# A change to a kernel

A Trainium2 kernel in Tile. Each change is traced through the code before it is run; then its result is given, and at the end why.

## The inputs

From the reference program:

~~~python
kernel_name = 'mk_xattn_seq_d4_seqx_r4_7b808c'
~~~

The reference program's inputs, by name, type and shape:

~~~text
x: float32 [8, 256, 512]
ctx_2048: float32 [8, 256, 512]
mask_1x1xSxS2_fc1: float32 [1, 1, 256, 256]
mask_Bx1xSxS2_ff1: float32 [8, 1, 256, 256]
L0_xattn_Wqkv0: float32 [3072, 256]
L0_xattn_Wqkv1: float32 [3072, 256]
L0_xattn_Winj0: float32 [3072, 256]
L0_xattn_Winj1: float32 [3072, 256]
L0_xattn_Wo: float32 [256, 1024]
L0_xattn_bo: float32 [256]
L0_xattn_r_w_bias: float32 [16, 64]
L1_xattn_ln1_w: float32 [512]
L1_xattn_ln1_b: float32 [512]
L1_xattn_ln2_w: float32 [512]
L1_xattn_ln2_b: float32 [512]
L1_xattn_maa_x: float32 [512]
L1_xattn_maa_w: float32 [512]
L1_xattn_maa_k: float32 [512]
L1_xattn_maa_v: float32 [512]
L1_xattn_maa_r: float32 [512]
L1_xattn_maa_g: float32 [512]
L1_xattn_maa_w1: float32 [512, 160]
L1_xattn_maa_w2: float32 [5, 32, 512]
L1_xattn_time_decay: float32 [512]
L1_xattn_decay_w1: float32 [512, 64]
L1_xattn_decay_w2: float32 [64, 512]
L1_xattn_faaaa: float32 [32, 16, 1]
L1_xattn_Wr: float32 [512, 512]
L1_xattn_Wk: float32 [512, 512]
L1_xattn_Wv: float32 [512, 512]
L1_xattn_Wg: float32 [512, 512]
L1_xattn_Wo: float32 [512, 512]
L1_xattn_gn_w: float32 [512]
L1_xattn_gn_b: float32 [512]
L1_xattn_fmaa_k: float32 [512]
L1_xattn_fmaa_r: float32 [512]
L1_xattn_fWk: float32 [512, 512]
L1_xattn_fWr: float32 [512, 512]
L1_xattn_fWv: float32 [512, 512]
L2_xattn_ln1_s: float32 [512]
L2_xattn_ln1_b: float32 [512]
L2_xattn_w_qkv: float32 [512, 1536]
L2_xattn_b_qkv: float32 [1536]
L2_xattn_w_ao: float32 [512, 512]
L2_xattn_b_ao: float32 [512]
L2_xattn_ln2_s: float32 [512]
L2_xattn_ln2_b: float32 [512]
L2_xattn_w_q: float32 [512, 512]
L2_xattn_b_q: float32 [512]
L2_xattn_w_kv: float32 [512, 1024]
L2_xattn_b_kv: float32 [1024]
L2_xattn_w_co: float32 [512, 512]
L2_xattn_b_co: float32 [512]
L2_xattn_ln3_s: float32 [512]
L2_xattn_ln3_b: float32 [512]
L2_xattn_w1: float32 [512, 2048]
L2_xattn_b1: float32 [2048]
L2_xattn_w2: float32 [2048, 512]
L2_xattn_b2: float32 [512]
L3_xattn_theta_w: float32 [128, 256]
L3_xattn_theta_b: float32 [128]
L3_xattn_phi_w: float32 [128, 256]
L3_xattn_phi_b: float32 [128]
L3_xattn_g_w: float32 [128, 256]
L3_xattn_g_b: float32 [128]
L3_xattn_w_w: float32 [256, 128]
L3_xattn_w_b: float32 [256]
L3_xattn_bn_gamma: float32 [256]
L3_xattn_bn_beta: float32 [256]
L3_xattn_bn_mean: float32 [256]
L3_xattn_bn_var: float32 [256]
~~~

## The kernel

This version passes the check below. Parts that the changes do not touch are left out, as marked.

~~~python
from contextlib import ExitStack
import numpy as np
import concourse.bass as bass
import concourse.tile as tile
from concourse import mybir
from concourse._compat import with_exitstack
from concourse.masks import make_identity
F32 = mybir.dt.float32
AF = mybir.ActivationFunctionType
ALU = mybir.AluOpType
AX = mybir.AxisListType
PSUM = bass.MemoryType.PSUM
P = 128
B, S, D = 8, 256, 512
ST = S // P
CT = D // P
EPS = 1e-5
PVEC = [
    ("bo", 2), ("rwb", 8),
    ("ln1_w", 4), ("ln1_b", 4), ("ln2_w", 4), ("ln2_b", 4),
    ("maa_x", 4), ("maa_w", 4), ("maa_k", 4), ("maa_v", 4), ("maa_r", 4), ("maa_g", 4),
    ("time_decay", 4), ("faaaa", 4), ("gn_w", 4), ("gn_b", 4), ("fmaa_k", 4), ("fmaa_r", 4),
    ("a_ln_s", 4), ("a_ln_b", 4), ("c_ln_s", 4), ("c_ln_b", 4), ("m_ln_s", 4), ("m_ln_b", 4),
    ("a_bq", 4), ("a_bk", 4), ("c_bq", 4), ("c_bk", 4), ("b1", 16),
    ("theta_b", 1), ("w_b", 2), ("bn_gamma", 2), ("bn_beta", 2), ("bn_mean", 2), ("bn_var", 2),
]
NPV = sum(n for _, n in PVEC)
PCOL, _at = {}, 0
for _n, _w in PVEC:
    PCOL[_n] = _at
    _at += _w
RVEC = [("a_bv", 512), ("a_bo", 512), ("c_bv", 512), ("c_bo", 512), ("b2", 512), ("pg_b", 256)]
NRV = sum(n for _, n in RVEC)
RCOL, _at = {}, 0
for _n, _w in RVEC:
    RCOL[_n] = _at
    _at += _w
class Ctx:
    pass
def ln_stats(g, pool, xb):
    nc = g.nc
    stats = pool.tile([P, ST, 6], F32, tag="ln_stats", name="ln_stats")
    mv = pool.tile([P, ST, 2], F32, tag="ln_mv", name="ln_mv")
    rstd = pool.tile([P, ST], F32, tag="ln_rstd", name="ln_rstd")
    for st in range(ST):
        nc.vector.bn_stats(stats[:, st, :], xb[:, st, :])
        nc.vector.bn_aggr(mv[:, st, :], stats[:, st, :])
    nc.scalar.activation(rstd, mv[:, :, 1], AF.Ln, bias=g.eps)
    nc.scalar.activation(rstd, rstd, AF.Exp, scale=-0.5)
    return mv, rstd
def ln_apply(g, xb, st_, xn):
    mv, rstd = st_
    for st in range(ST):
        g.nc.vector.tensor_scalar(
            xn[:, st, :], xb[:, st, :], mv[:, st, 0:1], rstd[:, st : st + 1],
            ALU.subtract, ALU.mult,
        )
    return xn
def transposed(g, mm, xn, w_col, b_col, dst, off):
    nc = g.nc
    for c2 in range(CT // 2):
        tp = mm("ln_tp")
        for j in range(2):
            ct = 2 * c2 + j
            for st in range(ST):
                nc.tensor.transpose(
                    tp[:, j, st * P : (st + 1) * P], xn[:, st, ct * P : (ct + 1) * P], g.ident
                )
        for j in range(2):
            ct = 2 * c2 + j
            nc.scalar.activation(
                dst[:, ct, off : off + S], tp[:, j, :], AF.Identity,
                bias=g.pv(b_col, ct), scale=g.pv(w_col, ct),
            )
def rows_of(halves):
    return [halves[k // 2][:, k % 2, :] for k in range(CT)]
class Filler:
    def __init__(self):
        self.at = {}
    def put(self, slot, fn):
        self.at.setdefault(slot, []).append(fn)
    def run(self, slot):
        for fn in self.at.pop(slot, ()):
            fn()
    def until(self, slot):
        for at in sorted(k for k in self.at if k <= slot):
            self.run(at)
def stage_l0(g, pools):
    nc, tc, I = g.nc, g.tc, g.I
    X = {}
    DH, NP, L = 64, 8, D
    wp, wk, sm, ps = pools("l0w", 1), pools("l0", 2), pools("l0s", 4), g.psum("l0p")
    raw, combos, acts = {}, {}, {}
# ... lines 94 to 100 stand in the diff
    def load_w(kind, b, i, ts=(0, 1), eng=nc.sync):
        for t in ts:
            shape = [P, 4, ST, P] if kind == "qk" else [P, 2, ST, 256]
            w = g.wpool.tile(shape, F32, tag="w", name="w" + kind)
            raw.setdefault((kind, b, i), []).append(w)
            eng.dma_start(out=w, in_=I["wqk"][i, t] if kind == "qk" else I["wv"][i // 2, i % 2, t])
    load_w("qk", 0, 0, (0,))
    load_u(0, nc.scalar, nc.sync)
    load_w("qk", 0, 0, (1,), nc.scalar)
    for i in range(2):
        load_w("v", 0, i, (0,))
        load_w("v", 0, i, (1,), nc.scalar)
    load_w("qk", 0, 1)
    nc.scalar.dma_start(out=WoT, in_=I["WoT"].rearrange("(k p) o -> p k o", p=P))
    ones = wp.tile([P, P], F32, name="ones")
    nc.vector.memset(ones, 1.0 / S)
    qs, ks, vs, vd, vrs, avs, pts = {}, {}, {}, {}, {}, {}, {}
    n_ev = 0
    def evac(dst, src):
        nonlocal n_ev
        if n_ev % 2:
            nc.scalar.copy(dst, src)
        else:
            nc.vector.tensor_copy(dst, src)
        n_ev += 1
    def qk_first(b, pr, t):
        zb, u = X[b], us[b]
        pp = ps.tile([P, L], F32, tag="mm", name="qkp", bufs=4)
        for ch in range(2):
            c = slice(ch * 256, ch * 256 + 256)
            for i, src in enumerate((zb, u)):
                for k in range(ST):
                    nc.tensor.matmul(
                        pp[:, c], lhsT=raw["qk", b, pr][t][:, 2 * ch + i, k, :], rhs=src[:, k, c],
                        start=(i == 0 and k == 0), stop=(i == 1 and k == ST - 1),
                    )
        if t == 0:
            q = qs[b, pr] = wk.tile([P, L], F32, tag="q", name="q", bufs=2)
            nc.vector.tensor_scalar(q, pp, g.pv("rwb", pr), None, ALU.add)
        else:
            k_ = ks[b, pr] = wk.tile([P, L], F32, tag="k", name="k", bufs=2)
            nc.scalar.copy(k_, pp)
    def act_sums(b):
        z, u = (x.rearrange("p k (h i l) -> p i k h l", h=2, i=2) for x in (X[b], us[b]))
        t = {n: wk.tile([P, ST, 2, P], F32, tag="ts", name=f"t{n}", bufs=6) for n in (1, 3)}
        sub = lambda e, *a: tc.keep_in_program_order(e.tensor_tensor(*a, ALU.subtract))
        for e, n, x, m, y in (
            (nc.gpsimd, 1, z[:, 1], 0, z[:, 0]), (nc.gpsimd, 3, u[:, 1], 0, z[:, 1]),
            (nc.vector, 2, u[:, 1], 1, None), (nc.vector, 4, u[:, 0], 2, None),
        ):
            y = t[m] if m else y
            for k in range(ST):
                if n not in t:
                    t[n] = wk.tile([P, ST, 2, P], F32, tag="ts", name=f"t{n}", bufs=6)
                sub(e, t[n][:, k], x[:, k], y[:, k])
                yield
        def tile_(src, i):
            return lambda hf, k: src[:, k, hf * 256 + i * P : hf * 256 + (i + 1) * P]
        def sums(n):
            return lambda hf, k: t[n][:, k, hf, :]
        acts[b] = dict(enumerate(
            (tile_(X[b], 0), tile_(us[b], 0), tile_(us[b], 1), sums(4), sums(1), sums(2), sums(3)), 1
        ))
        yield
    def weight_sums(kind, b, i):
        lo, hi = raw.pop((kind, b, i))
        if kind == "qk":
            a11, a12, a21, a22 = (
                w.rearrange("p (h s) k o -> p s h (k o)", s=2)[:, s] for w in (lo, hi) for s in range(2)
            )
            shape, of = [P, 2, 256], lambda w: lambda hf, k: w[:, hf, k * P : (k + 1) * P]
        else:
            a11, a12, a21, a22 = (w[:, s] for w in (lo, hi) for s in range(2))
            shape, of = [P, ST, 256], lambda w: lambda hf, k: w[:, k, :]
        s1, s2, s3, s4 = (wk.tile(shape, F32, tag="ws", name=f"s{n}", bufs=7) for n in (1, 2, 3, 4))
        nc.gpsimd.tensor_tensor(s1, a21, a22, ALU.add)
        nc.gpsimd.tensor_tensor(s2, s1, a11, ALU.subtract)
        nc.gpsimd.tensor_tensor(s3, a11, a21, ALU.subtract)
        nc.gpsimd.tensor_tensor(s4, a12, s2, ALU.subtract)
        combos[kind, b, i] = dict(enumerate(map(of, (a11, a12, s4, a22, s1, s2, s3)), 1))
    groups = {}
    def products(kind, b, i, *ns):
        bank = ps.tile([P, 2, 256], F32, tag="mm", name="gp", bufs=4)
        w, a = combos[kind, b, i], acts[b]
        for out, n in zip((bank[:, 0], bank[:, 1]), ns):
            for hf in range(2):
                for k in range(ST):
                    if kind == "qk":
                        nc.tensor.matmul(
                            out[:, hf * P : (hf + 1) * P], lhsT=w[n](hf, k), rhs=a[n](hf, k),
                            start=k == 0, stop=k == ST - 1,
                        )
                    elif hf == i % 2:
                        nc.tensor.matmul(out, lhsT=a[n](hf, k), rhs=w[n](hf, k), start=k == 0, stop=k == ST - 1)
        return bank
    def group(kind, b, i):
        b1, b2 = products(kind, b, i, 1, 5), products(kind, b, i, 2, 6)
        s15 = wk.tile([P, 2, 256], F32, tag="s15", name="s15", bufs=1)
        nc.scalar.copy(s15, b1)
        out = blocks(kind, b, i)
        add(kind, i, out[0], b2[:, 0], s15[:, 0], True)
        u2 = wk.tile([P, 256], F32, tag="u2", name="u2", bufs=1)
        nc.vector.tensor_tensor(u2, b2[:, 1], s15[:, 0], ALU.add)
        groups[kind, b, i] = out, s15, u2
    def group2(kind, b, i):
        b3, b4 = products(kind, b, i, 7, 3), products(kind, b, i, 4)
        combos.pop((kind, b, i))
        out, s15, u2 = groups.pop((kind, b, i))
        x, y = s15[:, 0], out[3]
        nc.gpsimd.tensor_tensor(x, u2, s15[:, 1], ALU.add)
        add(kind, i, y, b3[:, 0], u2, False)
        add(kind, i, out[1], b3[:, 1], x, True)
        add(kind, i, out[2], b4[:, 0], y, False)
        add(kind, i, out[3], y, s15[:, 1], False, nc.gpsimd)
        if kind == "v":
            store_v(b, i)
    def blocks(kind, b, i):
        if kind == "qk":
            q = qs[b, i] = wk.tile([P, L], F32, tag="q", name="q", bufs=2)
            k_ = ks[b, i] = wk.tile([P, L], F32, tag="k", name="k", bufs=2)
            return [
                t.rearrange("p (h i l) -> p i h l", h=2, i=2)[:, j] for t in (q, k_) for j in range(2)
            ]
        t = vs[b, i] = wk.tile([P, 2, 512], F32, tag="vT", name="vT", bufs=1)
        return [t[:, j, o * 256 : o * 256 + 256] for o in range(2) for j in range(2)]
    def add(kind, i, out, x, y, biased, eng=nc.vector):
        if kind == "qk":
            x, y = (t if len(t.shape) == 3 else t.rearrange("p (h l) -> p h l", h=2) for t in (x, y))
        if kind == "qk" and biased:
            eng.scalar_tensor_tensor(out, x, g.pv("rwb", i), y, ALU.add, ALU.add)
# ... lines 231 to 238 stand in the diff
            for h in range(2):
                r = slice(h * DH, (h + 1) * DH)
                nc.tensor.matmul(
                    sp[:, h, :], lhsT=qs[b, pr][r, ic], rhs=ks[b, pr][r, :], start=True, stop=True
# ... lines 243 to 282 stand in the diff
        pt, vr = pts.pop((b, pr)), vrs.pop((b, pr))
        av = [ps.tile([P, 4, 32], F32, tag="mm", name="av", bufs=4) for _ in range(4)]
        for kb in range(16):
            for r in range(4):
                rows_ = slice(32 * r, 32 * r + 32)
                for h in range(2):
                    nc.tensor.matmul(
                        av[r][h * DH : (h + 1) * DH], lhsT=vr[rows_, kb, h * DH : (h + 1) * DH],
                        rhs=pt[rows_, :, h, 32 * kb : 32 * kb + 32], start=(kb == 0), stop=(kb == 15),
                    )
        t = avs[b, pr] = wk.tile([P, L], F32, tag="av_sb", name="av_sb", bufs=8)
        for r in range(4):
            evac(t.rearrange("p (i r q) -> p r i q", i=4, r=4)[:, r], av[r])
    def out_proj(b, mt):
        zb = X[b]
        op = ps.tile([P, L], F32, tag="mm", name="op", bufs=4)
        for p in range(NP):
            nc.tensor.matmul(
                op, lhsT=WoT[:, p, mt * P : (mt + 1) * P], rhs=avs[b, p],
                start=(p == 0), stop=(p == NP - 1),
            )
        nc.vector.scalar_tensor_tensor(
            zb[:, mt, :], op, g.pv("bo", mt), zb[:, mt, :], ALU.add, ALU.add
        )
    rows = {}
    def norm_sum(b):
        zb = X[b]
        rows[b] = wk.tile([P, L], F32, tag="rs", name="zs", bufs=2)
        nc.gpsimd.tensor_tensor(rows[b], zb[:, 0, :], zb[:, 1, :], ALU.add)
    def norm_mean(b):
        zb = X[b]
        mp = ps.tile([P, L], F32, tag="mm", name="mp", bufs=4)
        nc.tensor.matmul(mp, lhsT=ones, rhs=rows.pop(b), start=True, stop=True)
        sq = [wk.tile([P, L], F32, tag="rs", name="sq", bufs=2) for _ in range(ST)]
        for k in range(ST):
            nc.vector.tensor_tensor(zb[:, k, :], zb[:, k, :], mp, ALU.subtract)
            nc.gpsimd.tensor_tensor(sq[k], zb[:, k, :], zb[:, k, :], ALU.mult)
        nc.gpsimd.tensor_tensor(sq[0], sq[0], sq[1], ALU.add)
        rows[b] = sq[0]
    def norm_var(b):
        zb = X[b]
        vp = ps.tile([P, L], F32, tag="mm", name="vp", bufs=4)
        nc.tensor.matmul(vp, lhsT=ones, rhs=rows.pop(b), start=True, stop=True)
        rs = wk.tile([P, L], F32, tag="rs", name="rs", bufs=2)
        nc.scalar.activation(rs, vp, AF.Ln, bias=g.eps)
        nc.scalar.activation(rs, rs, AF.Exp, scale=-0.5)
        for k in range(ST):
            nc.gpsimd.tensor_tensor(zb[:, k, :], zb[:, k, :], rs, ALU.mult)
    def store(b):
        g.x1[b] = g.dram([P, ST, D], f"x1_{b}")
        nc.sync.dma_start(out=g.x1[b], in_=X.pop(b))
    def slot(b, pr, hf):
        return (b * NP + pr) * 2 + hf
# ... lines 336 to 349 stand in the diff
            put_group(s - 3, "qk", b, 0)
        put_group(s - (4 if b else 2.8), "v", b, 0)
        put_group(s - (2 if b else 1.4), "v", b, 1)
        for i, at in ((1, -1), (2, 0), (3, 3), (4, 5), (5, 7), (6, 9), (7, 10.6)):
            put_group(s + at, "qk", b, i)
# ... lines 355 to 361 stand in the diff
        fill.put(slot(b + 1, 2, 0) + 0.4, lambda b=b: norm_mean(b))
        fill.put(slot(b + 1, 3, 0) + 0.4, lambda b=b: norm_var(b))
        fill.put(slot(b + 1, 4, 0) + 0.4, lambda b=b: store(b))
    for n in range(12):
        fill.put(8.95 + n, g.middle.load_const)
    fill.put(24.4, g.middle.scale_consts)
    fill.put(32.4, lambda: g.middle.early(sm, ps))
    for n, at in enumerate((114, 116, 117, 119, 119, 121, 123, 124, 125, 126, 127)):
        fill.put(at + 0.6, lambda n=n: g.middle.fill.until(n - 30))
    every = [(b, pr, hf) for b in range(B) for pr in range(NP) for hf in range(2)]
    qk_first(0, 0, 0)
    qk_first(0, 0, 1)
    raw.pop(("qk", 0, 0))
    list(act_sums(0))
    fill.until(-2)
    scores(*every[0])
    exp()
    exp()
    norm()
    norm()
    fill.until(-0.5)
    turn()
    turn()
    for n, at in enumerate(every):
        more = n + 1 < len(every)
        if more:
            scores(*every[n + 1])
            exp()
        fill.until(n + 0.3)
# ... lines 391 to 398 stand in the diff
            turn()
# ... lines 400 to 406 stand in the diff
    "maa_w1": (CT, 160), "maa_w2p": (D,), "maa_w2g": (D,), "decay_w1": (CT, 64), "decay_w2": (D,),
    "s0": (B, CT, 2, 8),
    "bones": (P,), "bmean": (P,), "cmean": (P,),
    "esel": (4, P), "gsel": (4, 32),
    "bfa": (CT, P),
}
NMB, NMC = (
    sum(int(np.prod(s)) for n, s in MCONST.items() if (list(MCONST).index(n) < 5) == first)
    for first in (True, False)
)
class Middle:
    def __init__(self, tc, g, cp, wpool):
        self.tc, self.g, self.cp, self.wpool = tc, g, cp, wpool
        self.consts = self.load_consts()
    def load_const(self):
        next(self.consts, None)
    def load_consts(self):
        tc, g, cp = self.tc, self.g, self.cp
        nc, I = g.nc, g.I
        self.c, at = {}, 0
        tile_ = cp.tile([P, NMB], F32, tag="constb", name="mconstb")
        for name, shape in MCONST.items():
            if name == "s0":
                tile_, at = cp.tile([P, NMC], F32, tag="constc", name="mconstc"), 0
            n = int(np.prod(shape))
            rows = {"maa_w2g": 32, "decay_w2": 64}.get(name, P)
            v = tile_[:rows, at : at + n]
            if len(shape) == 2:
                v = v.rearrange("p (a b) -> p a b", a=shape[0])
            elif len(shape) == 4:
                v = v.rearrange("p (a b c d) -> p a b c d", a=shape[0], b=shape[1], c=shape[2])
            self.c[name] = v
            at += n
            if name in ("maa_w1", "decay_w1"):
                src = I[name].rearrange("(k p) f -> p k f", p=P)
            elif name != "bfa":
                src = I[name]
            else:
                continue
            tc.keep_in_program_order(nc.gpsimd.dma_start(out=v, in_=src))
            yield
    def scale_consts(self):
        g = self.g
        nc = g.nc
        for ct in range(CT):
            nc.vector.tensor_scalar(
                self.c["bfa"][:, ct, :], self.c["bones"], g.pv("faaaa", ct), None, ALU.mult
            )
    def early(self, sm, ps):
        self.sm, self.ps, self.wk = sm, ps, None
        self.plan()
    def run(self, pools):
        self.wk, self.sm, psums = pools("tm", 2), pools("tms", 2), ExitStack()
        self.ps = psums.enter_context(self.tc.tile_pool(name="tmp", bufs=2, space=PSUM))
        return self.loop(psums)
    def plan(self):
        g, cp, wpool = self.g, self.cp, self.wpool
        nc, I = g.nc, g.I
        HS, NG = 16, 4
        w1, w2, w2g, d1, d2, s0, bones, bmean, cmean, esel, gsel, bfa = self.c.values()
        class sm:
            tile = staticmethod(lambda *a, **k: self.sm.tile(*a, **k))
        class ps:
            tile = staticmethod(lambda *a, **k: self.ps.tile(*a, **k))
        class wk:
            @staticmethod
            def tile(shape, dt, tag, name, **k):
                if self.wk is None:
                    return wpool.tile(shape, dt, tag="w", name=name)
                return self.wk.tile(shape, dt, tag=tag, name=name, **k)
        def xn(name):
            return wk.tile([P, CT, S], F32, tag="xn", bufs=6, name=name)
        def new(tag, bufs=2):
            return wk.tile([P, CT, S], F32, tag=tag, name=tag, bufs=bufs)
        bufs = [4]
        def mm(name):
            return ps.tile([P, 2, S], F32, tag="mm", name=name, bufs=bufs[0])
        def flat(bank):
            return bank.rearrange("p j s -> p (j s)")
        t_ = {}
# ... lines 487 to 628 left out
        def out_proj(b, st):
            xb = t_["xo", b]
            op = proj_s(b, "Wo", t_["g", b], st)
            nc.vector.tensor_tensor(xb[:, st, :], xb[:, st, :], op, ALU.add)
        vbs, rss, w4s, yps = {}, {}, {}, {}
        def spread(b, ct, hf):
            v_ = t_["v", b]
            vb = vbs[b, ct, hf] = ps.tile([P, NG, 2, S], F32, tag="vb", name="vb", bufs=1)
            for j in range(2):
                for n in range(NG):
                    r = slice(32 * n, 32 * n + 32)
                    nc.tensor.matmul(
                        vb[:, n, j, 1:S], lhsT=esel[r, 2 * hf + j, :], rhs=v_[r, ct, 0 : S - 1],
                        start=True, stop=True,
                    )
        def states(b, ct, hf):
            if hf == 0:
# ... lines 646 to 654 left out
            vb = vbs.pop((b, ct, hf)).rearrange("p n j l -> p (n j) l")
            nc.vector.tensor_copy(vb[:, :, 0], s0[:, b, ct, hf])
# ... lines 657 to 659 left out
            rss[b, ct, hf] = []
            for n2 in range(2):
# ... lines 662 to 668 left out
                rss[b, ct, hf].append(rs)
        def gather(b, ct, hf):
            if hf == 0:
# ... lines 672 to 675 left out
            rs2 = rss.pop((b, ct, hf))
            for j in range(2):
                for n in range(NG):
                    nc.tensor.matmul(
                        yp[32 * n : 32 * n + 32, :], lhsT=gsel[:, 2 * hf + j, :],
                        rhs=rs2[n // 2][:, 2 * (n % 2) + j, :],
                        start=(hf == 0 and j == 0), stop=(hf == 1 and j == 1),
                    )
            if hf == 1:
# ... lines 685 to 720 left out
        def store(b):
            g.x2[b] = g.dram([P, ST, D], f"x2_{b}")
            nc.sync.dma_start(out=g.x2[b], in_=t_.pop(("xo", b)))
# ... lines 724 to 799 left out
        def at_store(i):
            pre, b = runs[i]
            to = g.x3 if pre == "a_" else g.x4
            to[b] = g.dram([P, ST, D], f"x{pre}{b}")
            nc.sync.dma_start(out=to[b], in_=t_.pop(("axo", i)))
# ... lines 805 to 807 left out
            late = cp.tile([P, NMB], F32, tag="constb", name="lconstb")
# ... lines 809 to 815 left out
            late = cp.tile([P, NMC], F32, tag="constc", name="lconstc")
# ... lines 817 to 820 left out
        def scores(i, ct):
            sps = [mm("sp") for _ in range(NH)]
# ... lines 823 to 830 left out
            for h in range(NH):
                if h % 2 == 0:
                    pes.append(wk.tile([P, 2 * ST, S], F32, tag="a", name="pe", bufs=6))
                c = ST * (h % 2)
                nc.vector.tensor_tensor(pes[-1][:, c : c + ST, :], sps[h], t_["mk", i], ALU.mult)
        def masked(i, ct):
            nmaxs = t_["nmax", i, ct] = []
            for pe in t_["pe", i, ct]:
# ... lines 839 to 841 left out
                nmax = sm.tile([P, 2 * ST], F32, tag="nmax", name="nmax", bufs=4)
                nc.vector.tensor_reduce(nmax, pe, AX.X, ALU.max, negate=True)
                nmaxs.append(nmax)
        def softmax(i, ct):
            for pe, nmax in zip(t_["pe", i, ct], t_.pop(("nmax", i, ct))):
                ssum = sm.tile([P, 2 * ST], F32, tag="ssum", name="ssum", bufs=4)
                for r in range(2 * ST):
                    nc.scalar.activation(
                        pe[:, r, :], pe[:, r, :], AF.Exp, bias=nmax[:, r : r + 1],
                        accum_out=ssum[:, r : r + 1],
                    )
                rinv = sm.tile([P, 2 * ST], F32, tag="rinv", name="rinv", bufs=4)
                nc.vector.reciprocal(rinv, ssum)
# ... lines 855 to 858 left out
        def transposes(i, ct, h2):
            pe = t_["pe", i, ct][h2]
            pt = t_["pt", i, ct, h2] = wk.tile([P, 2, ST, S], F32, tag=("r", "w4")[h2], name="pt")
            for h in range(2):
# ... lines 863 to 868 left out
                evac(pt[:, h], tp)
        def values(i, ct):
            pts = [t_.pop(("pt", i, ct, h2)) for h2 in range(2)]
            if ct == 0:
                t_["cx", i] = wk.tile([P, CT, S], F32, tag="g", name="cx")
            cx = mm("cp")[:, 0, :]
            for kt in range(ST):
                for h in range(NH):
                    col = (NH * ct + h) * HD
                    nc.tensor.matmul(
                        cx[h * HD : (h + 1) * HD, :], lhsT=t_["av", i][:, kt, col : col + HD],
                        rhs=pts[h // 2][:, h % 2, kt, :], start=(kt == 0), stop=(kt == ST - 1),
                    )
            evac(t_["cx", i][:, ct, :], cx)
# ... lines 883 to 893 left out
        after = [
            (19.5, out_proj, 0), (19.8, out_proj, 1),
# ... lines 896 to 898 left out
            ((27.2, 30.4, 28.4), cm_v, 0), ((28.5, 30.6, 28.6), cm_v, 1), ((29.6, 31.6, 29.6), store),
# ... lines 900 to 905 left out
        fill = self.fill = Filler()
        for b in range(B):
            for at, fn, *args in steps + after:
                fill.put(when(b, at), lambda b=b, fn=fn, args=args: fn(b, *args))
        A0 = 8 * B
        for i in range(len(runs)):
# ... lines 912 to 915 left out
            ):
                fill.put(A0 + CT * i + at, lambda i=i, fn=fn, args=args: fn(i, *args))
        runs.append(("m_", 0))
        for at, fn in ((-6.1, at_fetch), (-5.6, at_norm), (-4.9, at_normed), (-4.3, at_norm_T)):
            fill.put(A0 + CT * (2 * B) + at, lambda fn=fn: fn(2 * B))
        fill.put(58, at_consts)
        fill.put(70, at_consts2)
# ... lines 923 to 928 left out
        for b in range(B):
            for W, lo, hi in uses:
                spans.append((when(b, lo), when(b, hi), lambda b=b, W=W: load(b, W)))
        for pre, i, q, kv, o in (("a_", 0, "w_qkv", "w_qkv", "w_ao"), ("c_", B, "w_q", "w_kv", "w_co")):
# ... lines 933 to 935 left out
            ):
                lo, hi = A0 + CT * i + lo, A0 + CT * (i + B - 1) + hi
                spans.append((lo, hi, lambda W=pre + W, src=src, col=col: at_load(W, src, col)))
        spans.sort(key=lambda x: x[0])
        free = [-9.0, -9.0, -2.9, -0.9, 2.3]
        for lo, hi, fn in spans:
# ... lines 942 to 944 left out
            fill.put(at + 0.01, fn)
            free.append(hi)
        def loop(psums):
            every = [(b, ct, hf) for b in range(B) for ct in range(CT) for hf in range(2)]
            bufs[0] = 3
            fill.until(-0.001)
            spread(*every[0])
            for n, at in enumerate(every):
                states(*at)
                fill.until(n + 0.95)
                if n:
                    gather(*every[n - 1])
                fill.until(n + 0.99)
                if n + 1 < len(every):
                    spread(*every[n + 1])
            gather(*every[-1])
# ... lines 961 to 963 left out
            every = [(i, ct) for i in range(2 * B) for ct in range(CT)]
            scores(*every[0])
            masked(*every[0])
            softmax(*every[0])
            fill.until(A0 + 0.5)
            for n, at in enumerate(every):
                ahead = every[n + 1 : n + 2]
# ... lines 971 to 976 left out
                fill.until(A0 + n + 0.5)
                for nxt in ahead:
                    softmax(*nxt)
                values(*at)
                fill.until(A0 + n + 0.99)
            fill.until(999)
# ... lines 983 to 985 left out
def stage_mlp(g, wk, sm, ps, ln0, l3):
    load, phi_g, product, theta, y, output = l3
    nc, X = g.nc, g.X
    lns, acts, w1s, w2s, hs, groups, sums, t_ = {0: ln0}, {}, {}, {}, {}, {}, {}, {}
    def mm(name):
        return ps.tile([P, 2, S], F32, tag="mm", name=name, bufs=4)
    def norm(b):
        t_["st", b] = ln_stats(g, sm, X[b])
    def normed(b):
        xn = wk.tile([P, ST, D], F32, tag="xn", name="xn", bufs=1)
        t_["xn", b] = ln_apply(g, X[b], t_.pop(("st", b)), xn)
# ... lines 997 to 999 left out
    def bias(b):
        for st in range(ST):
            nc.gpsimd.tensor_tensor(X[b][:, st, :], X[b][:, st, :], g.rv["b2"], ALU.add)
# ... lines 1003 to 1045 left out
        return wk.tile(shape, F32, tag=tag, name=name, bufs=bufs)
# ... lines 1047 to 1101 left out
    def added(b):
# ... lines 1103 to 1106 left out
        for st in range(ST):
            nc.gpsimd.tensor_tensor(X[b][:, st, :], X[b][:, st, :], c[:, st, :], ALU.add)
    every = [(b, q) for b in range(B) for q in range(4)]
# ... lines 1110 to 1113 left out
    for n, (b, q) in enumerate(every):
        if n + 2 < len(every):
            w1_sums(*every[n + 2])
# ... lines 1117 to 1122 left out
        if n + 1 < len(every):
            first_a(*every[n + 1])
# ... lines 1125 to 1132 left out
        if n + 1 < len(every):
            first_b(*every[n + 1])
            w2_sums(*every[n + 1])
        if n + 3 == len(every):
            load(0)
        if n + 1 == len(every):
# ... lines 1139 to 1153 left out
def stage_l3(g, cp, wk, sm, ps):
    nc, X, I, out = g.nc, g.X, g.I, g.out
# ... lines 1156 to 1166 left out
        return ps.tile([P, D], F32, tag="mm", name=name, bufs=4)
    def row(name):
        return wk.tile([P, D], F32, tag="ws", name=name, bufs=13)
# ... lines 1170 to 1195 left out
        t_["mm", b] = wk.tile([P, P], F32, tag="mb", name="mm")
        nc.scalar.mul(t_["mm", b], mp[:, 0:P], 1.0 / D)
    def theta(b):
        tp = bank("thp")
        for k in range(ST):
            nc.tensor.matmul(tp, lhsT=thw[:, k, :], rhs=X[b][:, k, :], start=(k == 0), stop=(k == ST - 1))
# ... lines 1202 to 1205 left out
        nc.tensor.matmul(yp, lhsT=t_.pop(("mm", b)), rhs=t_.pop(("th", b)), start=True, stop=True)
        t_["y", b] = row("y")
        nc.scalar.copy(t_["y", b], yp)
    def output(b):
        y_ = t_.pop(("y", b))
        to = out[b].rearrange("(t p) c -> p t c", p=P)
        for t in range(ST):
# ... lines 1213 to 1215 left out
            nc.gpsimd.tensor_tensor(o, o, X[b][:, t, :], ALU.add)
            nc.sync.dma_start(out=to[:, t, :], in_=o)
    return load, phi_g, product, theta, y, output
@with_exitstack
def fused_layers(ctx: ExitStack, tc: tile.TileContext, I, out):
    nc = tc.nc
    g = Ctx()
    g.nc, g.tc, g.I, g.out = nc, tc, I, out
# ... lines 1224 to 1244 left out
    def weight(pool, src, col=0, name="w"):
        src, halves = src.rearrange("(k p) o -> p k o", p=P), []
        for i in (0, 2):
            halves.append(pool.tile([P, 2, D], F32, tag="w", name=name))
# ... lines 1249 to 1251 left out
    cp = ctx.enter_context(tc.tile_pool(name="const", bufs=1))
    g.cp = cp
    wpool = g.wpool = ctx.enter_context(tc.tile_pool(name="weights", bufs=10))
    middle = g.middle = Middle(tc, g, cp, wpool)
    every = {getattr(mybir.EngineType, n) for n in ("PE", "DVE", "Activation", "Pool")}
    with stack, tc.manual_schedule(engines=every):
# ... lines 1258 to 1260 left out
    xp = ctx.enter_context(tc.tile_pool(name="resident", bufs=1))
    X = g.X = [xp.tile([P, ST, D], F32, name=f"X{b}") for b in range(B)]
    wk = ctx.enter_context(tc.tile_pool(name="wk", bufs=2))
    sm = ctx.enter_context(tc.tile_pool(name="sm", bufs=2))
# ... lines 1265 to 1269 left out
    for b in range(B):
        nc.sync.dma_start(out=X[b], in_=g.x4[b])
# ... lines 1272 to 1359 left out
~~~

## The check

Each version is built for the chip and then run in the instruction-level simulator with its race detector on. The run must end, and the outputs must be finite and agree with the reference within bounds. A version can fail by a data race, a semaphore race, a deadlock, NaN or inf, wrong values, a read of memory that it has not written, or a refusal by the build. The simulator fills memory that was never written with NaN and refuses most reads of bytes that still belong to an earlier tile. Tile gives a tile its slot at its first write; tiles of one tag take their slots in the order in which the code first writes them, while other ready work may be reordered; a deadlock over slots is found when the kernel is built.

## Change 1, to the kernel above

~~~diff
--- before.py
+++ after.py
@@ -94,7 +94,7 @@
     WoT = wp.tile([P, NP, S], F32, name="WoT")
     us = {}
     def load_u(b, e0=nc.sync, e1=nc.sync):
-        X[b] = wk.tile([P, ST, L], F32, tag="x", name="x", bufs=2)
+        X[b] = wk.tile([P, ST, L], F32, tag="x", name="x", bufs=3)
         tc.keep_in_program_order(e0.dma_start(out=X[b], in_=I["x"][b].rearrange("(k p) l -> p k l", p=P)))
         us[b] = wk.tile([P, ST, L], F32, tag="u", name="u", bufs=2)
         tc.keep_in_program_order(e1.dma_start(out=us[b], in_=I["ctx"][b].rearrange("(k p) l -> p k l", p=P)))
@@ -231,8 +231,6 @@
         else:
             eng.tensor_tensor(out, x, y, ALU.add)
     def scores(b, pr, hf):
-        if hf == 0:
-            pts[b, pr] = wk.tile([P, 4, 2, L], F32, tag="pt", name="pt", bufs=2)
         for it in (2 * hf, 2 * hf + 1):
             ic = slice(it * P, (it + 1) * P)
             sp = ps.tile([P, 2, L], F32, tag="s", name="sp", bufs=2)
@@ -243,40 +241,43 @@
                 )
             nmax = sm.tile([P, 2], F32, tag="nmax", name="nmax")
             nc.vector.tensor_reduce(nmax, sp, AX.X, ALU.max, negate=True)
-            maxs.append((sp, nmax, pts[b, pr][:, it]))
+            maxs.append((sp, nmax, (b, pr, it)))
     maxs, exps, probs = [], [], []
     def exp():
-        sp, nmax, pt = maxs.pop(0)
+        sp, nmax, of = maxs.pop(0)
         nc.scalar.mul(nmax, nmax, 1.0 / DH ** 0.5)
-        pe = wk.tile([P, 2, L], F32, tag="pe", name="pe", bufs=3)
+        pe = wk.tile([P, 2, L], F32, tag="pe", name="pe", bufs=4)
         ssum = sm.tile([P, 2], F32, tag="ssum", name="ssum")
         for h in range(2):
             nc.scalar.activation(
                 pe[:, h, :], sp[:, h, :], AF.Exp, bias=nmax[:, h : h + 1], scale=1.0 / DH ** 0.5,
                 accum_out=ssum[:, h : h + 1],
             )
-        exps.append((pe, ssum, pt))
+        exps.append((pe, ssum, of))
     def norm():
-        pe, ssum, pt = exps.pop(0)
+        pe, ssum, of = exps.pop(0)
         rinv = sm.tile([P, 2], F32, tag="rinv", name="rinv")
         nc.vector.reciprocal(rinv, ssum)
         nc.gpsimd.tensor_scalar(pe[:, 0, :], pe[:, 0, :], rinv[:, 0:1], 1.0, ALU.mult, ALU.mult)
         nc.scalar.mul(pe[:, 1, :], pe[:, 1, :], rinv[:, 1:2])
-        probs.append((pt, pe))
+        probs.append((pe, of))
     def turn():
-        nc.vector.transpose(*probs.pop(0))
+        pe, (b, pr, it) = probs.pop(0)
+        if it == 0:
+            pts[b, pr] = wk.tile([P, 4, 2, L], F32, tag="pt", name="pt", bufs=1)
+        nc.vector.transpose(pts[b, pr][:, it], pe)
     def store_v(b, i):
         if i % 2 == 0:
             vd[b, i // 2] = g.dram([4, 32, 16, P], f"v{b}_{i // 2}")
         t = vs.pop((b, i))
-        for j in range(2):
-            for r in range(4):
-                nc.sync.dma_start(
-                    out=vd[b, i // 2][:, :, 4 * (2 * (i % 2) + j) + r, :].rearrange("n k c -> k n c"),
-                    in_=t[32 * r : 32 * r + 32, j, :].rearrange("k (n c) -> k n c", n=4),
-                )
+        to = vd[b, i // 2].rearrange("n k (j r) c -> r k j n c", r=4)
+        for r in range(4):
+            nc.sync.dma_start(
+                out=to[r, :, 2 * (i % 2) : 2 * (i % 2) + 2],
+                in_=t[32 * r : 32 * r + 32].rearrange("k j (n c) -> k j n c", n=4),
+            )
     def load_v(b, pr):
-        vr = vrs[b, pr] = wk.tile([P, 16, P], F32, tag="vr", name="vr", bufs=1)
+        vr = vrs[b, pr] = wk.tile([P, 16, P], F32, tag="vr", name="vr", bufs=2)
         for r in range(4):
             nc.sync.dma_start(out=vr[32 * r : 32 * r + 32], in_=vd[b, pr // 4][pr % 4])
     def values(b, pr):
@@ -336,14 +337,14 @@
     fill = Filler()
     def put_group(at, *of):
         if of not in raw:
-            fill.put(at - 6, lambda: load_w(*of))
+            fill.put(at - 5.5, lambda: load_w(*of))
         fill.put(at - 1.4, lambda: weight_sums(*of))
         fill.put(at + 0.2, lambda: group(*of))
         fill.put(at + 0.5, lambda: group2(*of))
     for b in range(B):
         s = slot(b, 0, 0)
         if b:
-            fill.put(s - 11, lambda b=b: load_u(b))
+            fill.put(s - 13, lambda b=b: load_u(b))
             steps = act_sums(b)
             for at in (-8.6, -8.1, -7.6, -7.1, -4.6, -4.4, -4.2, -4.1, -4.05):
                 fill.put(s + at, lambda steps=steps: next(steps))
@@ -355,7 +356,7 @@
         put_group(s + 4, "v", b, 2)
         put_group(s + 6, "v", b, 3)
         for pr in range(NP):
-            fill.put(s + 2 * pr + 0.6, lambda b=b, pr=pr: load_v(b, pr))
+            fill.put(s + 2 * pr - 0.4, lambda b=b, pr=pr: load_v(b, pr))
         for mt in range(ST):
             fill.put(slot(b + 1, 0, 1) + 0.2 + 0.2 * mt, lambda b=b, mt=mt: out_proj(b, mt))
         fill.put(slot(b + 1, 1, 0) + 0.4, lambda b=b: norm_sum(b))
@@ -391,8 +392,8 @@
         if more:
             exp()
             norm()
-        if n and at[2] == 0:
-            values(*every[n - 1][:2])
+        if at[2] == 1:
+            values(*at[:2])
         fill.until(n + 0.55)
         if more:
             norm()
@@ -400,7 +401,6 @@
         fill.until(n + 0.9)
         if more:
             turn()
-    values(*every[-1][:2])
     fill.put(128.95, lambda: g.middle.fill.until(-10))
     fill.until(999)
 MCONST = {
~~~

### Trace

1. The hunks in order.
   - `load_u`: tag `x` goes from 2 to 3 slots.
   - `scores`/`exp`/`norm`/`turn`: `pt` is now created in `turn` at `it == 0`. Tag `pt` goes from 2 slots to 1 and `pe` from 3 to 4. An index `(b, pr, it)` travels in place of the slice.
   - `store_v`: eight DMAs become four, with a rearranged view `to` of the DRAM tile.
   - `load_v`: tag `vr` goes from 1 slot to 2.
   - `put_group`: weights load at `at - 5.5` instead of `at - 6`. `load_u(b)` runs at `s - 13` instead of `s - 11`.
   - `load_v` is queued at `s + 2 * pr - 0.4` instead of `+ 0.6`.
   - The main loop calls `values(*at[:2])` when `at[2] == 1`, in the pair's own second half, where it used to run in the next pair's first half. The trailing `values` call is gone.

2. Space per partition. `x` is 2·512·4 = 4096 bytes, so +4096. `pe` is 2·512·4 = 4096, so +4096. `vr` is 16·128·4 = 8192, so +8192. `pt` is 4·2·512·4 = 16384, so −16384. The sum is 0, so the pool does not grow.

3. Is `pts[b, pr]` set before it is read, with all four parts? Before the loop, `scores(*every[0])` and two `turn()` calls write `it` 0 and 1 of pair (0,0). Iteration n issues the scores and both turns of `every[n + 1]`. At n=0 that gives `it` 2 and 3. At n=1, `at` is (0,0,1), and `values(0, 0)` comes before the turn that creates `pts[0, 1]`. All four parts exist by then. At the last n, 127, `more` is false, but `at[2] == 1`, so `values(7, 7)` still runs. The removed trailing call is replaced.

4. Can one `pt` slot block? The first `turn` of the next pair, on VectorE, waits for the matmuls of `values`, which are issued earlier on TensorE. That wait points backwards in the code, so it closes as long as `values` itself can finish.

5. `store_v` indices. The old row index was `4 * (2 * (i % 2) + j) + r`. The new `(j r)` split with `r=4` gives 4·J + r, with J in `2 * (i % 2) : 2 * (i % 2) + 2`. The destination has shape [32, 2, 4, 128], as does `t[32r:32r+32]` split with `n=4`. The same bytes land. The destination keeps four dims that do not merge (k step 2048, j step 512, n step 65536, c step 1). The Trainium skill does not say that this is refused, so no fault is claimed from it.

6. Does `load_v` still come after the store? For b=0, `group2("v", 0, 1)` sits at −1.4 + 0.5 = −0.9 and `load_v(0, 0)` at −0.4. For pr=4, `group2` of v 3 sits at 6.5 and the load at 7.6. For b=1, v 1 sits at 14.5 and the load at 15.6. `values(0, 0)` runs at n=1, after the load, which `fill.until(0.3)` ran. This order holds.

7. `x` with three slots. `load_u(b)` at s−13 finds `X[b-1]` and `X[b-2]` live. `X[b-2]` is stored at `slot(b-1, 4, 0) + 0.4` = s−7.6, and `X[b-3]` at s−23.6. The third slot covers the earlier load. `u[b-2]` had its last product near s−20.9, so two `u` slots suffice.

8. Weight slots. A load now lives from at−5.5 to at+0.5, which is shorter than before. The last one, at 117.1, now falls after the middle stage's call at 116.6. The tiles that call allocates are in lines left out, so nothing is claimed there.

9. What else does moving `values` reorder? It writes `t = avs[b, pr] = wk.tile(..., tag="av_sb", bufs=8)`, and there are NP = 8 pairs per batch. Pairs (0,0) to (0,7) fill all eight slots. The ninth tile is that of `values(1, 0)`, and its first write needs a slot that `avs[0, p]` gives back.
   - The readers are in `out_proj(0, mt)`, which reads `rhs=avs[b, p]` for every p. It is queued at `slot(b + 1, 0, 1) + 0.2 + 0.2 * mt`.
   - slot(1,0,1) = (8+0)·2+1 = 17, so mt=0 sits at 17.2 and mt=1 at 17.4.

10. Question: does `values(1, 0)` come after both readers? In the old code it ran at n=18, after 17.2 and 17.4. In the new code it runs at n=17, where `at` is (1,0,1). Order within n=17:
   - `scores`, `exp`
   - `fill.until(17.3)`, which runs 17.2 (mt=0) and leaves 17.4
   - `exp`, `norm`
   - `values(1, 0)`
   - `fill.until(17.55)`, which only now runs `out_proj(0, 1)`

   So the ninth `av_sb` tile is first written ahead of the last reader of all eight earlier ones. No slot is free then, because each `avs[0, p]` still has the mt=1 matmul to come.

11. Could `out_proj(0, 1)` overtake and free a slot? It needs `op = ps.tile(..., tag="mm", bufs=4)`. `values(1, 0)` has just taken four `mm` tiles, `av[0]` to `av[3]`, which are all four slots of that tag. They are freed only by `evac(t..., av[r])`. Those copies write `t`, which has no slot until `out_proj(0, 1)` has read the old tiles. Tiles of one tag are first written in code order, so `op` follows the four `av` tiles.

    The cycle is: evac of `av` waits for an `av_sb` slot; the slot waits for the matmuls of `out_proj(0, 1)`; those wait for an `mm` bank; the bank waits for the evac. Independent queues do not break it, since each edge is a slot or a data wait.

12. Does any earlier batch boundary hide it? Pairs (0,0) to (0,7) run at n = 1, 3, ..., 15 and take slots 1 to 8 freely. n=17 is the first reuse, and it blocks on every schedule. No printed line releases `avs` earlier.

13. Weighing: the `pt`, `vr`, `x` and DRAM index changes close, and the four-dim DMA remains an open but unsupported doubt. The slot cycle at n=17 follows from printed numbers alone: 8 slots, 4 banks, and 17.4 against 17.3. The forecast is a deadlock over slots, found when the kernel is built.

Verdict before the run: it deadlocks (chance of passing: 4 in 100).

### Result

The version deadlocked.

~~~text
DeadlockException: Deadlock detected!
Tile lconstb_23195 (needed by I-23196, InstDMACopy from kernel.py::810) is waiting for a slot of tag 'constb' of pool 'const' (bufs=1); all of that tag's slots are held by mconstb_1530.
Tile lconstc_24461 (needed by I-24462, InstDMACopy from kernel.py::817) is waiting for a slot of tag 'constc' of pool 'const' (bufs=1); all of that tag's slots are held by mconstc_2339.
Tile wqk_3159 (needed by I-3160, InstDMACopy from kernel.py::106) is waiting for a slot of tag 'w' of pool 'weights' (bufs=10); all of that tag's slots are held by wqk_2300, wqk_2302, wqk_2607, wqk_2609, wqk_2884, wqk_2886, wv_2383, wv_2385, wv_2692, wv_2694.
Tile av_sb_2869 (needed by I-2870, InstTensorCopy from kernel.py::124) is waiting for a slot of tag 'av_sb' (without tag= or offset=, a tile's tag is its name) of pool 'l0' (bufs=8); all of that tag's slots are held by av_sb_1135, av_sb_1427, av_sb_1706, av_sb_1990, av_sb_2276, av_sb_2583, av_sb_578, av_sb_830.
Tile op_2874 (needed by I-2875, InstMatmult from kernel.py::301) is waiting for a slot of tag 'mm' of pool 'l0p' (bufs=4); all of that tag's slots are held by av_2737, av_2738, av_2739, av_2740.
Tile vr_3487 (needed by I-3488, InstDMACopy from kernel.py::282) is waiting for a slot of tag 'vr' (without tag= or offset=, a tile's tag is its name) of pool 'l0' (bufs=2); all of that tag's slots are held by vr_2902, vr_3177.
If the tiles on a line above must be live at the same time, raise bufs= for their tag or give some of them another tag.
  line 1356, in kernel: with tile.TileContext(nc) as tc:
~~~

## Trying a fix

Steps 9 to 11 found this fault. `av_sb_2869` is the ninth tile, for `values(1, 0)`, behind eight held slots; `op_2874` is the bank of `out_proj(0, 1)`, behind `av_2737` to `av_2740`. A repair must put both `out_proj` calls before 17.3.

~~~diff
--- before.py
+++ after.py
@@ -359,5 +359,5 @@
             fill.put(s + 2 * pr - 0.4, lambda b=b, pr=pr: load_v(b, pr))
         for mt in range(ST):
-            fill.put(slot(b + 1, 0, 1) + 0.2 + 0.2 * mt, lambda b=b, mt=mt: out_proj(b, mt))
+            fill.put(slot(b + 1, 0, 1) + 0.1 + 0.1 * mt, lambda b=b, mt=mt: out_proj(b, mt))
         fill.put(slot(b + 1, 1, 0) + 0.4, lambda b=b: norm_sum(b))
         fill.put(slot(b + 1, 2, 0) + 0.4, lambda b=b: norm_mean(b))
~~~

The calls move to 17.1 and 17.2, after `values(0, 7)` at n=15 and before `values(1, 0)`, so all readers of the eight `av_sb` tiles precede the ninth. Each call takes one `mm` bank, freed by its own vector add, and no space is added. `norm_sum` stays later, at 18.4. The remaining risks are the four-dim `store_v` DMA and the weight slots near 117, where left-out lines matter; both look likely to hold. Chance of passing: 84 in 100.

The patched version was refused by the build.

~~~text
ValueError: Unable to balance aps with more than 3 dims for APs v0_0_210 and vT_181 with shapes [32, 2, 4, 128] and [32, 8, 1, 128]; aps [[2048, 32], [512, 2], [65536, 4], [1, 128]] and [[1024, 32], [128, 8], [1, 1], [1, 128]]
  Generated at kernel.py:275
  line 1356, in kernel: with tile.TileContext(nc) as tc:
~~~

### A second try, on top of the first

The first fault is gone: the run names no slot wait. Another fault that it hid now shows, the one step 5 left as a doubt. The message pairs `v0_0_210`, shape [32, 2, 4, 128] with steps 2048, 512, 65536 and 1, with `vT_181`, given as shape [32, 8, 1, 128]. In `vT` a row is 1024 elements and j and n merge, as 512 is 4 · 128. In the DRAM tile n steps 65536 and j steps 512, so no two neighbouring dims merge, and four remain where the build balances at most three. The `store_v` hunk set this off by folding j into each DMA. A repair must give each DMA three dims, k, n and c. Taking j by index on both sides does so and keeps the DRAM layout that `load_v` reads; changing that layout would touch the loads too. No other changed DMA has four dims.

~~~diff
--- before.py
+++ after.py
@@ -273,8 +273,9 @@
         to = vd[b, i // 2].rearrange("n k (j r) c -> r k j n c", r=4)
         for r in range(4):
-            nc.sync.dma_start(
-                out=to[r, :, 2 * (i % 2) : 2 * (i % 2) + 2],
-                in_=t[32 * r : 32 * r + 32].rearrange("k j (n c) -> k j n c", n=4),
-            )
+            for j in range(2):
+                nc.sync.dma_start(
+                    out=to[r, :, 2 * (i % 2) + j],
+                    in_=t[32 * r : 32 * r + 32, j, :].rearrange("k (n c) -> k n c", n=4),
+                )
     def load_v(b, pr):
         vr = vrs[b, pr] = wk.tile([P, 16, P], F32, tag="vr", name="vr", bufs=2)
~~~

Each DMA now has shape [32, 4, 128] on both sides, the form the passing kernel used, and row `2 * (i % 2) + j` of the split view with r is the old row `4 * (2 * (i % 2) + j) + r`. The count returns to eight DMAs per call, and no space is added. What remains is a value or race fault from the moved `values` and `load_v`; the printed order shows none, so passing is likely. Chance of passing: 90 in 100.

The patched version passed the check.

The run confirms that both patches together pass the check; the patched version was not run on a chip. They cure the faults, but give up the change's four-DMA store: eight DMAs per call again. The first cause's "must put both `out_proj` calls before 17.3" is too strict: `mt=0` was there already, and issuing `mt=1` anywhere before `values(1, 0)` serves. The second try's "must give each DMA three dims, k, n and c" is too strict as well: taking n by index, which leaves k, j and c, also stays within three. The first try's forecast guessed at left-out lines for the weight slots.

## Why change 1 failed

The rule that decides the deadlock is in the check's text: tiles of one tag are first written in the order of the code. A reader that frees an old tile, if it is issued after the producer of the new one, must therefore not need a bank that this producer holds until it has written the new tile. Before the change, `values(1, 0)` at n=18 came after both readers, and this protected the tags.

The second rule comes from the build's refusal: a DMA is refused if either of its access patterns still needs more than three dims after merging; here only the DRAM side did. The old store took j by index, one DMA for each j and r, and so stayed within three. The patch does so again and leaves the DRAM layout alone, so `load_v` reads the same rows.

On a chip. The build stops while the instructions are being ordered, so no program exists and nothing reaches a chip.

The trace in hindsight. The forecast was right about the deadlock. Steps 9 to 11 decided it, and they hold. The patched version keeps `at - 5.5`, as it keeps the `x`, `pt` and `vr` counts of steps 2, 4 and 7. Step 5 was right that the same bytes land and that four dims do not merge, but it left the form as an open doubt. Step 13 weighed it as unsupported, and the first try's forecast took it as likely to hold. The build refused it once the deadlock was gone, so change 1 carried two faults and the first message showed one.

To carry over. When a change moves a producer earlier in a software-pipelined schedule, check at the first reuse of its output tag that every reader of the old tiles is issued before it, and whether the producer holds the banks those readers need. When a change folds a loop into one DMA, count the dims that stay on each side after merging: more than three on either side are refused.
